# A change to a kernel

A Trainium2 kernel in Tile for eight cores. Each change is traced through the code before it is run; then its result is given, and at the end why.

## The inputs

From the reference program:

~~~python
kernel_name = 'mk_seq_postln_d1_jaxref_r4_88f30e'
~~~

The reference program's inputs, by name, type and shape, before any split over the cores:

~~~text
L0_attn_x: bfloat16 [16, 512, 256]
L0_attn_qkv_w: bfloat16 [768, 256]
L0_attn_proj_w: bfloat16 [256, 256]
L0_attn_proj_b: bfloat16 [256]
L0_attn_slopes: bfloat16 [16]
L0_ffn_routing_W: bfloat16 [8, 256]
L0_ffn_expert_bias: bfloat16 [8]
L0_ffn_sW1: bfloat16 [256, 128]
L0_ffn_sb1: bfloat16 [128]
L0_ffn_sW2: bfloat16 [128, 256]
L0_ffn_sb2: bfloat16 [256]
L0_ffn_rW1: bfloat16 [8, 256, 128]
L0_ffn_rb1: bfloat16 [8, 128]
L0_ffn_rW2: bfloat16 [8, 128, 256]
L0_ffn_rb2: bfloat16 [8, 256]
~~~

## The kernel

This version passes the check below. Parts that the changes do not touch are left out, as marked.

~~~python
import ml_dtypes
import numpy as np
from concourse import bass, mybir
from concourse.bass import MemoryType
BF = mybir.dt.bfloat16
F32 = mybir.dt.float32
U32 = mybir.dt.uint32
ACT = mybir.ActivationFunctionType
ALU = mybir.AluOpType
AX = mybir.AxisListType
EXP_SET = "natural_log_exp_and_others"
SILU_SET = "silu_and_others"
GROUPS = [(0, 6), (6, 5), (11, 5)]
GROUP_OF = [g for g, (_, n) in enumerate(GROUPS) for _ in range(n)]
HALF = 64
# ... lines 16 to 18 left out
def _constants():
    bf = ml_dtypes.bfloat16
    ident = np.eye(128, dtype=np.float32)
    inv = (1.0 / 10000.0 ** (np.arange(0, 16, 2, dtype=np.float32) / np.float32(16))).astype(np.float32)
    ang = (np.arange(512, dtype=np.float32)[:, None] * inv[None, :]).astype(np.float32)
    sin = np.tile(np.sin(ang).T, (8, 1))
    cos = np.tile(np.cos(ang).T, (16, 1))
    sin = np.concatenate([sin, -sin], axis=0)
    dist = np.minimum(np.arange(128)[:, None] - np.arange(128)[None, :], 0).astype(np.float32)
# ... lines 28 to 30 left out
    for g0, n in GROUPS:
        for i in range(n):
            for half in (0, HALF):
                hmask[half + i * 8 : half + i * 8 + 8, g0 + i] = 1.0
    k = np.arange(512)
    krow = np.zeros((16, 512), np.float32)
    krow[0] = k % 128
    krow[1] = k // 128 * 128
    krow[2:11] = 1.0
    qrow = np.zeros((16, 512), np.float32)
    qrow[0:2] = 1.0
    for i in range(9):
        qrow[2 + i] = -(2.0**i) * (k >> i & 1)
    ind = np.zeros((8, 8, 256), np.float32)
    for e in range(8):
        ind[e, e, :] = 1.0
    pack = lambda *a: np.ascontiguousarray(np.concatenate(a, axis=1).astype(bf))
    return (
        pack(ident),
        pack(cos, sin),
        pack(dist, hmask, amask),
# ... lines 52 to 57 stand in the diff
    out = outs[0]
    consts = [nc.inline_tensor(a, name=f"const{i}") for i, a in enumerate(_constants())]
    groups = [list(range(8))]
    with (
        tc.tile_pool(name="const", bufs=1) as cp,
# ... lines 63 to 69 stand in the diff
        tc.tile_pool(name="po", bufs=1, space=MemoryType.PSUM) as ps_o,
        nc.allow_low_precision(reason="bf16 activations"),
        tc.manual_schedule(
            engines={
                mybir.EngineType.PE,
                mybir.EngineType.Activation,
                mybir.EngineType.DVE,
                mybir.EngineType.Pool,
            }
        ),
    ):
        ident_t = cp.tile([128, 128], BF, name="ident")
        ident = ident_t[:]
        nc.sync.dma_start(out=ident, in_=consts[0][:, :])
        xs = bp.tile([128, 8, 256], BF, name="xs")
        xv = x_in[:, :, :].flatten_outer_dims().rearrange("(t p) c -> p t c", p=128)
        nc.scalar.dma_start(out=xs[:, 0:4, :], in_=xv[:, 0:4, :])
        wn = bp.tile([128, 6, 256], BF, name="wn")
        wv = ins["L0_attn_qkv_w"][:, :].rearrange("(t p) c -> p t c", p=128)
        nc.sync.dma_start(out=wn[:, 0:4:2, :], in_=wv[:, 0:4:2, :])
# ... lines 90 to 93 left out
        dist, hmask, amask = dm[:, 0:128], dm[:, 128:144], dm[:, 144:160]
        slb = cp.tile([128, 16], BF, name="slb")
        nc.scalar.dma_start(out=slb[:], in_=ins["L0_attn_slopes"][:].unsqueeze(0).to_broadcast([128, 16]))
        kt = bp.tile([128, 2, 2, 3, 512], BF, name="kt")
        qg = bp.tile([128, 2, 3, 512], BF, name="qg")
        kq = consts[3][:, :].rearrange("r (t n) -> r t n", t=3)
        for v in range(2):
            nc.gpsimd.dma_start(
                out=kt[KR:128, v, :, :, :].rearrange("p b g n -> p (b g) n"),
                in_=kq[:, v : v + 1, :].to_broadcast([16, 6, 512]),
            )
        nc.gpsimd.dma_start(
            out=qg[KR:128, :, :, :].rearrange("p b g n -> p (b g) n"), in_=kq[:, 2:3, :].to_broadcast([16, 6, 512])
# ... lines 107 to 109 left out
        nc.sync.dma_start(out=xs[:, 4:8, :], in_=xv[:, 4:8, :])
        pwn = bp.tile([128, 2, 256], BF, name="pwn")
        nc.sync.dma_start(out=pwn[:], in_=ins["L0_attn_proj_w"][:, :].rearrange("(t p) c -> p t c", p=128))
        pbb = bp.tile([128, 256], BF, name="pbb")
        nc.sync.dma_start(out=pbb[:], in_=ins["L0_attn_proj_b"][:].unsqueeze(0).to_broadcast([128, 256]))
# ... lines 115 to 117 left out
        nc.sync.dma_start(out=ebb[:], in_=ins["L0_ffn_expert_bias"][:].unsqueeze(0).to_broadcast([128, 8]))
        w1 = bp.tile([128, 9, 2, 128], BF, name="w1")
        for e in range(8):
            nc.sync.dma_start(out=w1[:, e, :, :], in_=ins["L0_ffn_rW1"][e, :, :].rearrange("(t p) h -> p t h", p=128))
        nc.sync.dma_start(out=w1[:, 8, :, :], in_=ins["L0_ffn_sW1"][:, :].rearrange("(t p) h -> p t h", p=128))
        w2 = bp.tile([128, 9, 256], BF, name="w2")
        nc.sync.dma_start(out=w2[:, 0:8, :], in_=ins["L0_ffn_rW2"][:, :, :].rearrange("e h d -> h e d"))
        nc.sync.dma_start(out=w2[:, 8, :], in_=ins["L0_ffn_sW2"][:, :])
        ind = cp.tile([8, 8, 256], BF, name="ind")
        nc.sync.dma_start(out=ind[:], in_=consts[4][:, :].rearrange("e (a n) -> e a n", a=8))
        b1n = cp.tile([9, 128], BF, name="b1n")
        nc.sync.dma_start(out=b1n[0:8, :], in_=ins["L0_ffn_rb1"][:, :])
        nc.sync.dma_start(out=b1n[8:9, :], in_=ins["L0_ffn_sb1"][:].unsqueeze(0))
        b2 = cp.tile([9, 256], BF, name="b2")
        nc.sync.dma_start(out=b2[0:8, :], in_=ins["L0_ffn_rb2"][:, :])
        nc.sync.dma_start(out=b2[8:9, :], in_=ins["L0_ffn_sb2"][:].unsqueeze(0))
        nc.scalar.preload_act_table_set(EXP_SET)
        qm = bp.tile([128, 16, 1024], BF, name="qm")
        warm = cp.tile([128, 512], BF, name="warm")
        nc.vector.memset(warm[:], 0.0)
        wg = bp.tile([128, 2, 2, 3, 128], BF, name="wg")
        nc.vector.memset(wg[:].rearrange("p a c g n -> p (a c g n)").bitcast(U32), 0)
        sl8 = cp.tile([128, 16], F32, name="sl8")
        nc.vector.tensor_scalar(sl8[:], slb[:], 8.0, None, op0=ALU.mult)
        sv = cp.tile([128, 16], F32, name="sv")
        nc.vector.scalar_tensor_tensor(sv[:], slb[:], 32.0, amask, op0=ALU.mult, op1=ALU.mult)
        nc.vector.tensor_add(sv[:], sv[:], hmask)
        edec = bp.tile([128, 16, 128], BF, name="edec")
        vt = bp.tile([128, 8, 16, 17], BF, name="vt")
        nc.gpsimd.memset(vt[:, :, :, 16:17], 1.0)
        xT = bp.tile([128, 2, 2, 512], BF, name="xT")
        vpT = bp.tile([128, 2, 2, 256], BF, name="vpT")
        wps = ps_h.tile([128, 512], F32, name="h")
        for i in range(9):
            nc.tensor.matmul(wps[:], lhsT=warm[:, 0:128], rhs=warm[:], start=True, stop=True)
        def cchunk(t, cc):
            return t[:, cc * 128 : (cc + 1) * 128]
        def copy(engine, dst, src):
            if engine == "act":
                nc.scalar.copy(dst, src)
            elif engine == "pool":
                nc.gpsimd.tensor_copy(dst, src)
            else:
                nc.vector.tensor_copy(dst, src)
        def w_rows(g, t, heads, first, engines):
            g0, n = GROUPS[g]
            lo, hi = heads
            for which in range(2):
                src = t[:, which, :, (lo - first) * 16 : (hi - first) * 16].rearrange(
                    "p c (h a d) -> p c h a d", a=2, d=8
                )
                for half in range(2):
                    dst = wg[:, which, :, g, half * HALF + (lo - g0) * 8 : half * HALF + (hi - g0) * 8]
                    copy(engines[which], dst.rearrange("p c (h d) -> p c h d", d=8), src[:, :, :, half, :])
        def w_pose(half, pool, name):
            t = pool.tile([128, 2, 2, 128], BF, name=name)
            for which in range(2):
# ... lines 175 to 200 stand in the diff
                    lhsT=wg[:, which, cc, g, :],
                    rhs=xT[:, b, cc, lo:hi],
                    start=cc == 0,
# ... lines 204 to 363 stand in the diff
                        nc.tensor.matmul(
                            s[:, i, kb, c0:c1],
                            lhsT=kt[:, biased, b, g, kb * 128 : kb * 128 + 128],
                            rhs=qm[:, h, q0 + c0 : q0 + c1],
                            start=True,
# ... lines 369 to 405 stand in the diff
                            rhs=vt[:, b * 4 + kb, h, :],
# ... lines 407 to 457 stand in the diff
                    nc.tensor.matmul(
                        y[:, t, :],
                        lhsT=osT[:, cc, t * 128 : t * 128 + 128],
                        rhs=vpT[:, 1, cc, :],
# ... lines 462 to 483 stand in the diff
                    nc.tensor.matmul(
                        lg_ps[:, t, :],
                        lhsT=x1T[:, cc, t * 128 : t * 128 + 128],
                        rhs=rwT[:, cc, :],
# ... lines 488 to 531 stand in the diff
                    for i in range(per):
                        for cc in range(2):
                            nc.tensor.matmul(
                                t[:, bank * per + i, :],
                                lhsT=w1[:, e0 + i, cc, :],
                                rhs=x1T[:, cc, :],
# ... lines 538 to 556 stand in the diff
                        lhsT=(g[:, e, :] if e < 8 else hs[:, 8, :])[:, t * 128 : t * 128 + 128],
                        rhs=w2[:, e, :],
# ... lines 559 to 632 stand in the diff
                inc = cc.remote_dma_broadcast_einops(
                    every[:],
                    res[:].rearrange("p t c -> p (t c)"),
                    remote_sem=recv,
                    repeat="R p f -> S p R f",
                )
                cc.wait_inc(recv, inc, acquire=[every[:]])
# ... lines 640 to 681 stand in the diff
~~~

## The check

Each version is built for the chip and then run in the instruction-level simulator with its race detector on. The run must end, and the outputs must be finite and agree with the reference within bounds. A version can fail by a data race, a semaphore race, a deadlock, NaN or inf, wrong values, a read of memory that it has not written, or a refusal by the build. The simulator fills memory that was never written with NaN and refuses most reads of bytes that still belong to an earlier tile. Tile gives a tile its slot at its first write; tiles of one tag take their slots in the order in which the code first writes them, while other ready work may be reordered; a deadlock over slots is found when the kernel is built. The race detector takes semaphore waits and drains, with what follows from them, as order. Queue order serves between TensorE's matmuls and transposes, except in the row-tile case below; on another engine it does not order a compute instruction's write after an earlier compute instruction's read, whatever the distance. It also counts as data races, when nothing orders them, two engines on one PSUM bank and 32-partition quadrant, reads included; two matmuls from different row tiles of one tiling mode into one bank and quadrant; and two Pool instructions in which different Q7 cores both read or both write the same 16 partitions, the cores being counted from each operand's start partition. A wait on an engine's compute instruction covers its earlier compute instructions. Most reads of SBUF or PSUM bytes last written under another tensor's name are refused, padding included.

## Change 1, to the kernel above

~~~diff
--- before.py
+++ after.py
@@ -52,6 +52,79 @@
         pack(np.zeros_like(krow), krow, qrow),
         pack(ind.reshape(8, 2048)),
     )
+class Weave:
+    HOP = 0.2
+    def __init__(self, slots):
+        self.free = dict.fromkeys(("PE", "ACT", "DVE", "POOL", "NONE"), 0.0)
+        self.slots = {name: (count, []) for name, count in slots.items()}
+        self.events = {}
+        self.locks = {}
+        self.threads = []
+        self.now = None
+    def add(self, gen, lead=0.0, at=0.0):
+        self._advance(dict(gen=gen, lead=lead, ready=at, eng=None, handles={}))
+    def _advance(self, th):
+        prev, self.now = self.now, th
+        th["next"] = next(th["gen"], None)
+        self.now = prev
+        if th["next"] is not None and th not in self.threads:
+            self.threads.append(th)
+        elif th["next"] is None and th in self.threads:
+            self.threads.remove(th)
+    def set(self, key, delay=0.0):
+        self.events[key] = self.now["ready"] + delay
+    def release(self, name):
+        self.slots[name][1][self.now["handles"][name].pop(0)] = self.now["ready"]
+    def lock(self, name, value):
+        self.locks[name] = self.now if value else None
+    def _start(self, th):
+        nxt = th["next"]
+        if nxt[0] == "wait":
+            t = self.events.get(nxt[1])
+            return None if t is None else max(t - 100, 0)
+        eng, _, *acquire = nxt
+        start = max(self.free[eng], th["ready"] + (self.HOP if th["eng"] not in (None, eng) else 0.0))
+        for name in acquire:
+            if name in self.slots:
+                count, allocs = self.slots[name]
+                if len(allocs) >= count:
+                    t = allocs[len(allocs) - count]
+                    if t is None:
+                        return None
+                    start = max(start, t + self.HOP)
+            owner = self.locks.get(name)
+            if owner is not None and owner is not th:
+                return None
+        owner = self.locks.get(eng)
+        if owner is not None and owner is not th:
+            return None
+        return start
+    def run(self):
+        while self.threads:
+            best = None
+            for th in self.threads:
+                start = self._start(th)
+                if start is not None and (best is None or start - th["lead"] < best[0]):
+                    best = (start - th["lead"], start, th)
+            assert best is not None, [th["next"] for th in self.threads]
+            _, start, th = best
+            nxt = th["next"]
+            if nxt[0] == "wait":
+                t = self.events[nxt[1]]
+                if t > th["ready"]:
+                    th["ready"], th["eng"] = t, "EVENT"
+            else:
+                eng, dur, *acquire = nxt
+                for name in acquire:
+                    if name in self.slots:
+                        allocs = self.slots[name][1]
+                        th["handles"].setdefault(name, []).append(len(allocs))
+                        allocs.append(None)
+                th["ready"] = start + dur
+                th["eng"] = eng
+                if eng != "NONE":
+                    self.free[eng] = start + dur
+            self._advance(th)
 def kernel(tc, ins, outs):
     nc = tc.nc
     x_in = ins["L0_attn_x"]
@@ -63,7 +136,7 @@
         tc.tile_pool(name="big", bufs=1) as bp,
         tc.tile_pool(name="work", bufs=2) as wp,
         tc.tile_pool(name="dram", bufs=1, space=MemoryType.DRAM) as dp,
-        tc.tile_pool(name="ppool", bufs=5) as pp,
+        tc.tile_pool(name="ppool", bufs=6) as pp,
         tc.tile_pool(name="ps", bufs=2, space=MemoryType.PSUM) as ps_s,
         tc.tile_pool(name="ph", bufs=2, space=MemoryType.PSUM) as ps_h,
         tc.tile_pool(name="py", bufs=1, space=MemoryType.PSUM) as ps_y,
@@ -175,26 +248,31 @@
                 for cc in range(2):
                     nc.tensor.transpose(t[:, which, cc, :], cchunk(wn[:, which * 2 + half, :], cc), ident)
             return t
-        def x_pose(b, engines, pool, name):
+        def x_pose(b, pool, name):
             t = pool.tile([128, 2, 512], BF, name=name)
             for cc in range(2):
                 for i in range(4):
                     nc.tensor.transpose(t[:, cc, i * 128 : i * 128 + 128], cchunk(xs[:, b * 4 + i, :], cc), ident)
-            for cc in range(2):
-                copy(engines[cc], xT[:, b, cc, :], t[:, cc, :])
+            return t
         def vp_pose(a):
             src, base = ((wn, 4), (pwn, 0))[a]
             t = ps_h.tile([128, 2, 256], BF, name="h")
             for cc in range(2):
                 for i in range(2):
                     nc.tensor.transpose(t[:, cc, i * 128 : i * 128 + 128], cchunk(src[:, base + i, :], cc), ident)
-            nc.vector.tensor_copy(vpT[:, a, :, :], t[:])
-        x_pose(0, ("act", "dve"), ps_s, "s")
+            return t
+        x0 = x_pose(0, ps_s, "s")
+        nc.scalar.copy(xT[:, 0, 0, :], x0[:, 0, :])
         w0 = w_pose(0, ps_s, "s")
         w_rows(0, w0, (0, 6), 0, ("dve", "act"))
-        def rope(b, g, which, pool, lo=0, hi=512, early=False):
+        nc.vector.tensor_copy(xT[:, 0, 1, :], x0[:, 1, :])
+        W = Weave(dict(h=2, s=2, y=1, p=6))
+        pe = lambda cols: cols / 1950.0
+        def rope(b, g, which, lo=0, hi=512, early=False):
             w = hi - lo
-            t = (ps_s if early else ps_h).tile([128, 512], F32, name="s" if early else "h")
+            bank = "s" if early else "h"
+            yield ("PE", pe(2 * w), bank)
+            t = (ps_s if early else ps_h).tile([128, 512], F32, name=bank)
             for cc in range(2):
                 nc.tensor.matmul(
                     t[:, 0:w],
@@ -204,160 +282,140 @@
                     stop=cc == 1,
                 )
             src = t
+            d = 0.085 + w * 0.00101
             if early:
+                yield ("ACT", 0.05 + w / 1200)
                 src = wp.tile([128, 512], BF, name="ropein")
                 nc.scalar.copy(src[:, 0:w], t[:, 0:w])
-            yield 1024
+                W.release(bank)
+                d = 0.07 + w * 0.00052
             tmp = wp.tile([128, 2, 512], BF, name="ropetmp")
+            yield ("DVE", d)
             nc.vector.tensor_mul(tmp[0:HALF, 1, 0:w], src[HALF:128, 0:w], cst[HALF:128, 1, lo:hi])
+            yield ("DVE", d)
             nc.vector.tensor_mul(tmp[HALF:128, 1, 0:w], src[0:HALF, 0:w], cst[0:HALF, 1, lo:hi])
+            yield ("DVE", d)
             nc.vector.tensor_mul(tmp[:, 0, 0:w], src[:, 0:w], cst[:, 0, lo:hi])
+            if not early:
+                W.release(bank)
             a0, a1 = tmp[0:KR, 0, 0:w], tmp[0:KR, 1, 0:w]
+            yield ("DVE", 0.15 + w * 0.00052)
             if which == 1:
                 nc.vector.tensor_add(kt[0:KR, 0, b, g, lo:hi], a0, a1)
+                yield ("ACT", 0.5) if early else ("POOL", 0.55)
                 copy("act" if early else "pool", kt[0:KR, 1, b, g, lo:hi], kt[0:KR, 0, b, g, lo:hi])
+                W.set(("k", b, g))
             else:
                 nc.vector.tensor_add(qg[0:KR, b, g, lo:hi], a0, a1)
-            yield 0
-        def qmask(b, h, lo=0, hi=512):
-            nc.vector.tensor_scalar(
-                qm[:, h, b * 512 + lo : b * 512 + hi],
-                qg[:, b, GROUP_OF[h], lo:hi],
-                sv[:, h : h + 1],
-                None,
-                op0=ALU.mult,
-            )
-        def decay(h):
-            nc.scalar.activation(edec[:, h, :], dist, ACT.Exp, scale=sl8[:, h : h + 1])
-        def group(b, g):
-            yield from rope(b, g, 0, ps_h)
-            yield from rope(b, g, 1, ps_h)
-            g0, n = GROUPS[g]
-            for h in range(g0, g0 + n):
-                qmask(b, h)
-                if b == 0:
-                    decay(h)
-                if (h - g0) % 2:
-                    yield 0
-            done.add((b, 0, g))
-            done.add((b, 2, g))
-        def vproj(b, pair):
-            t = ps_h.tile([128, 2, 256], F32, name="h")
-            for i in range(2):
-                tok = pair * 2 + i
-                for cc in range(2):
-                    nc.tensor.matmul(
-                        t[:, i, :],
-                        lhsT=xT[:, b, cc, tok * 128 : tok * 128 + 128],
-                        rhs=vpT[:, 0, cc, :],
-                        start=cc == 0,
-                        stop=cc == 1,
+                for h in range(GROUPS[g][0], sum(GROUPS[g])):
+                    yield ("DVE", 0.14 + w * 0.00025)
+                    nc.vector.tensor_scalar(
+                        qm[:, h, b * 512 + lo : b * 512 + hi], qg[:, b, g, lo:hi], sv[:, h : h + 1], None, op0=ALU.mult
                     )
-            nc.vector.tensor_copy(
-                vt[:, b * 4 + pair * 2 : b * 4 + pair * 2 + 2, :, 0:16],
-                t[:].rearrange("p t (h d) -> p t h d", h=16),
-            )
-        def run(gen):
-            for _ in gen:
-                pass
-        first = [rope(0, 0, 1, None, early=True), rope(0, 0, 0, None, 0, 256, early=True)]
-        for f in first + first:
-            next(f)
-        for i in range(16):
-            nc.tensor.matmul(wps[:], lhsT=warm[:, 0:128], rhs=warm[:], start=True, stop=True)
-        for h in range(2):
-            qmask(0, h, 0, 256)
-        for h in range(3):
-            decay(h)
+                    for j0 in range(lo // 128, hi // 128):
+                        W.set(("q", b, j0, h))
+        def decays(h0, h1):
+            for h in range(h0, h1):
+                yield ("ACT", 0.29)
+                nc.scalar.activation(edec[:, h, :], dist, ACT.Exp, scale=sl8[:, h : h + 1])
+                W.set(("e", h))
+        def vproj(b):
+            yield ("wait", "vpT")
+            for pair in range(2):
+                yield ("PE", pe(1024), "h")
+                t = ps_h.tile([128, 2, 256], F32, name="h")
+                for i in range(2):
+                    tok = pair * 2 + i
+                    for cc in range(2):
+                        nc.tensor.matmul(
+                            t[:, i, :],
+                            lhsT=xT[:, b, cc, tok * 128 : tok * 128 + 128],
+                            rhs=vpT[:, 0, cc, :],
+                            start=cc == 0,
+                            stop=cc == 1,
+                        )
+                yield ("DVE", 0.6)
+                nc.vector.tensor_copy(
+                    vt[:, b * 4 + pair * 2 : b * 4 + pair * 2 + 2, :, 0:16],
+                    t[:].rearrange("p t (h d) -> p t h d", h=16),
+                )
+                W.release("h")
+            W.set(("v", b))
+        def vp_thread(a):
+            yield ("PE", pe(512), "h")
+            t = vp_pose(a)
+            yield ("DVE", 0.33)
+            nc.vector.tensor_copy(vpT[:, a, :, :], t[:])
+            W.release("h")
+            W.set(("vpT", "pT")[a])
+        def w_thread():
+            for half, moves in ((1, ((1, (8, 11), 8), (2, (11, 16), 8))), (0, ((1, (6, 8), 0),))):
+                yield ("PE", pe(512), "h")
+                t = w_pose(half, ps_h, "h")
+                for g, heads, first in moves:
+                    yield ("DVE", 0.45)
+                    w_rows(g, t, heads, first, ("dve", "dve"))
+                W.release("h")
+                W.set(("w", half))
+        def x_thread(b):
+            yield ("PE", pe(1024), "h")
+            t = x_pose(b, ps_h, "h")
+            for cc in range(2):
+                yield ("DVE", 0.33)
+                nc.vector.tensor_copy(xT[:, b, cc, :], t[:, cc, :])
+            W.release("h")
+            W.set(("x", b))
         rwT = cp.tile([128, 2, 8], BF, name="rwT")
         b1T = cp.tile([128, 9], F32, name="b1T")
         xb = bp.tile([128, 8, 256], BF, name="xb")
-        def small_pose():
+        def small_thread():
+            yield ("PE", 0.2, "h")
             t = ps_h.tile([128, 512], BF, name="h")
             for cc in range(2):
                 nc.tensor.transpose(t[:, cc * 8 : cc * 8 + 8], cchunk(rwn[:], cc), ident[0:8, 0:8])
             nc.tensor.transpose(t[:, 16:25], b1n[:], ident[0:9, 0:9])
+            yield ("DVE", 0.2)
             nc.vector.tensor_copy(rwT[:], t[:, 0:16].rearrange("p (c e) -> p c e", c=2))
             nc.vector.tensor_copy(b1T[:], t[:, 16:25])
-        done = set()
-        def startup():
-            for h in range(2, 6):
-                qmask(0, h, 0, 256)
-            done.add((0, 0, 0))
-            yield 0
-            vp_pose(0)
-            yield 512
-            for pair in range(2):
-                vproj(0, pair)
-                yield 1024
-            done.add(("v", 0))
-            decay(3)
-            yield 0
-            decay(4)
-            yield 0
-            decay(5)
-            yield from rope(0, 0, 0, None, 256, 512)
-            for h in range(6):
-                qmask(0, h, 256, 512)
-                if h % 2:
-                    yield 0
-            done.add((0, 2, 0))
-            w1_ = w_pose(1, ps_h, "h")
-            w_rows(1, w1_, (8, 11), 8, ("dve", "dve"))
-            w_rows(2, w1_, (11, 16), 8, ("dve", "dve"))
-            yield 512
-            w0_ = w_pose(0, ps_h, "h")
-            w_rows(1, w0_, (6, 8), 0, ("dve", "dve"))
-            yield 512
-            yield from group(0, 1)
-            yield from group(0, 2)
-            x_pose(1, ("dve", "dve"), ps_h, "h")
-            yield 1024
-            yield from group(1, 0)
-            vp_pose(1)
-            yield 512
-            small_pose()
-            yield 100
-            done.add("small")
-            for t in range(8):
-                nc.gpsimd.tensor_add(xb[:, t, :], xs[:, t, :], pbb[:])
-                if t % 2:
-                    yield 0
-            done.add("xb")
-            for pair in range(2):
-                vproj(1, pair)
-                yield 1024
-            done.add(("v", 1))
-            yield from group(1, 1)
-            yield from group(1, 2)
-        prep = startup()
-        def need(key):
-            spent = 0
-            while key not in done:
-                c = next(prep, None)
-                assert key in done or c is not None, key
-                spent += c or 0
-            return spent
+            W.release("h")
+            W.set("small")
+            for i in range(8):
+                yield ("POOL", 0.62)
+                nc.gpsimd.tensor_add(xb[:, i, :], xs[:, i, :], pbb[:])
+            W.set("xb")
+        def first_q():
+            yield from rope(0, 0, 0, 0, 256, early=True)
+        def later(*gens):
+            for g in gens:
+                yield from g
+        def after(keys, gen):
+            for key in keys:
+                yield ("wait", key)
+            yield from gen
         units = [(0, 0, 2), (0, 2, 2), (1, 0, 2), (1, 2, 1), (1, 3, 1)]
         tiles = []
         for g0, n in GROUPS:
             tiles += [(u, h) for u in range(2) for h in range(g0, g0 + n)]
         for u in range(2, len(units)):
             tiles += [(u, h) for h in range(0, 16, 2 // units[u][2])]
-        p_tiles = {}
-        pv_tiles = {}
         o_tiles = {}
-        finished = []
         flushes = []
         pv_bank = ps_o.tile([128, 2, 2, 6, 17], F32, name="o")
-        def scores(n):
+        def tile_thread(n):
             u, h0 = tiles[n]
             b, j0, w = units[u]
             q0 = b * 512 + j0 * 128
-            W = w * 128
-            s = ps_s.tile([128, 2 // w, 4, W], F32, name="s")
-            for i in range(2 // w):
-                h = h0 + i
+            QW = w * 128
+            heads = range(h0, h0 + 2 // w)
+            if n:
+                yield ("wait", ("sc", n - 1))
+            for h in heads:
+                yield ("wait", ("k", b, GROUP_OF[h]))
+                for j in range(j0, j0 + w):
+                    yield ("wait", ("q", b, j, h))
+            yield ("PE", 0.55, "s", "window")
+            s = ps_s.tile([128, 2 // w, 4, QW], F32, name="s")
+            for i, h in enumerate(heads):
                 g = GROUP_OF[h]
                 for kb in range(4):
                     def mm(biased, c0, c1):
@@ -369,37 +427,43 @@
                             stop=True,
                         )
                     if kb < j0:
-                        mm(1, 0, W)
+                        mm(1, 0, QW)
                     elif kb == j0:
                         mm(0, 0, 128)
                         if w == 2:
                             mm(1, 128, 256)
                     else:
-                        mm(0, 0, W)
+                        mm(0, 0, QW)
+            W.set(("sc", n))
+            yield ("ACT", 0.9, "p")
             p = pp.tile([128, 1408], BF, name="p")
             nc.scalar.activation(p[:, 0:1024], s[:].rearrange("p i k q -> p (i k q)"), ACT.Exp, scale=0.25)
+            W.release("s")
+            for h in heads:
+                yield ("wait", ("e", h))
+            if n:
+                yield ("wait", ("diag", n - 1))
+            yield ("POOL", 0.62)
             if w == 2:
                 d = p[:, j0 * 256 : j0 * 256 + 768].rearrange("p (a n) -> p a n", a=2)[:, :, 0:128]
                 nc.gpsimd.tensor_mul(d, d, edec[:, h0, :].unsqueeze(1).to_broadcast([128, 2, 128]))
             else:
                 d = p[:, j0 * 128 : j0 * 128 + 1024].rearrange("p (a n) -> p a n", a=2)[:, :, 0:128]
                 nc.gpsimd.tensor_mul(d, d, edec[:, h0 : h0 + 2, :])
-            p_tiles[n] = p
-        def pv(n):
-            u, h0 = tiles[n]
-            b, j0, w = units[u]
-            W = w * 128
-            p = p_tiles.pop(n)
-            for i in range(2 // w):
-                h = h0 + i
+            W.set(("diag", n))
+            if n:
+                yield ("wait", ("pv", n - 1))
+            yield ("wait", ("v", b))
+            for i, h in enumerate(heads):
                 g0, gn = GROUPS[GROUP_OF[h]]
                 hi = h - g0
-                if hi == 0:
-                    pv_tiles[u] = pv_bank[:, len(flushes) % 2]
-                o = pv_tiles[u]
+                if hi == 0 and flushes:
+                    yield ("wait", ("flush", len(flushes) - 1))
+                yield ("PE", 0.2 if w == 2 else 0.1)
+                o = pv_bank[:, len(flushes) % 2]
                 for jq in range(w):
                     for kb in range(4):
-                        c = (i * 4 + kb) * W + jq * 128
+                        c = (i * 4 + kb) * QW + jq * 128
                         nc.tensor.matmul(
                             o[:, jq, hi, :],
                             lhsT=p[:, c : c + 128],
@@ -407,51 +471,69 @@
                             start=kb == 0,
                             stop=kb == 3,
                         )
+                if i == len(heads) - 1:
+                    W.release("p")
+                    W.set(("pv", n))
                 if hi == gn - 1:
-                    if u not in o_tiles:
-                        o_tiles[u] = wp.tile([128, w, 256], BF, name="osb", bufs=3)
-                    r = wp.tile([128, 2, 6], F32, name="rsum")
-                    nc.vector.reciprocal(r[:, 0:w, 0:gn], o[:, 0:w, 0:gn, 16])
-                    nc.vector.tensor_mul(
-                        o_tiles[u][:, :, g0 * 16 : (g0 + gn) * 16].rearrange("p j (h d) -> p j h d", d=16),
-                        o[:, 0:w, 0:gn, 0:16],
-                        r[:, 0:w, 0:gn].unsqueeze(3).to_broadcast([128, w, gn, 16]),
-                    )
+                    k = len(flushes)
                     flushes.append(u)
-                    if h == 15:
-                        finished.append(u)
+                    W.add(flush(k, u, h, o), lead=0.6, at=W.now["ready"] + W.HOP)
+        def flush(k, u, h, o):
+            w = units[u][2]
+            g0, gn = GROUPS[GROUP_OF[h]]
+            if u not in o_tiles:
+                o_tiles[u] = wp.tile([128, w, 256], BF, name="osb", bufs=3)
+            r = wp.tile([128, 2, 6], F32, name="rsum")
+            yield ("DVE", 0.24)
+            nc.vector.reciprocal(r[:, 0:w, 0:gn], o[:, 0:w, 0:gn, 16])
+            yield ("DVE", 0.3)
+            nc.vector.tensor_mul(
+                o_tiles[u][:, :, g0 * 16 : (g0 + gn) * 16].rearrange("p j (h d) -> p j h d", d=16),
+                o[:, 0:w, 0:gn, 0:16],
+                r[:, 0:w, 0:gn].unsqueeze(3).to_broadcast([128, w, gn, 16]),
+            )
+            W.set(("flush", k))
+            if h == 15:
+                W.add(post(u, u == len(units) - 1), lead=0.1 - 0.02 * u, at=W.now["ready"] + W.HOP)
         eps = cp.tile([128, 1], F32, name="eps")
-        nc.vector.memset(eps[:], 1e-5)
-        def layernorm_stats(y, w, tag):
+        nc.gpsimd.memset(eps[:], 1e-5)
+        cTs = bp.tile([9, 5, 256], BF, name="cT")
+        nc.gpsimd.memset(cTs[:], 1.0)
+        def ln_stats(y, w, tag):
             mv = wp.tile([128, w, 2], F32, name="mv" + tag)
             for t in range(w):
+                yield ("DVE", 0.45)
                 stats = wp.tile([128, 6], F32, name="bst" + tag)
                 nc.vector.bn_stats(stats[:], y[:, t, :])
                 nc.vector.bn_aggr(mv[:, t, :], stats[:])
-            return mv
-        def layernorm_rstd(mv, w, tag):
+            yield ("ACT", 0.5)
             rstd = wp.tile([128, w], F32, name="rstd" + tag)
             nc.scalar.activation(rstd[:], mv[:, :, 1], ACT.Ln, bias=eps[:])
             nc.scalar.activation(rstd[:], rstd[:], ACT.Exp, scale=-0.5)
-            return rstd
-        def layernorm_apply(dst, y, mv, rstd, w):
-            for t in range(w):
+            return mv, rstd
+        def ln_apply(dst, y, w, mv, rstd):
+            for t in range(w):
+                yield ("DVE", 0.45)
                 nc.vector.tensor_scalar(
                     dst[:, t, :], y[:, t, :], mv[:, t, 0:1], rstd[:, t : t + 1], op0=ALU.subtract, op1=ALU.mult
                 )
-        lock = []
-        def post(u, tail=False):
+        def post(u, tail):
             b, j0, w = units[u]
-            W = w * 128
+            T = w * 128
             t0 = b * 4 + j0
             osb = o_tiles[u]
-            ot = ps_h.tile([128, 2, W], BF, name="h")
+            for key in ("small", "xb", "pT"):
+                yield ("wait", key)
+            yield ("PE", pe(2 * T), "h")
+            ot = ps_h.tile([128, 2, T], BF, name="h")
             for cc in range(2):
                 for t in range(w):
                     nc.tensor.transpose(ot[:, cc, t * 128 : t * 128 + 128], cchunk(osb[:, t, :], cc), ident)
-            osT = wp.tile([128, 2, W], BF, name="osT")
+            yield ("DVE", 0.08 + T * 0.001)
+            osT = wp.tile([128, 2, T], BF, name="osT")
             nc.vector.tensor_copy(osT[:], ot[:])
-            yield W * 2
+            W.release("h")
+            yield ("PE", pe(4 * T), "h")
             y = ps_h.tile([128, w, 256], F32, name="h")
             for t in range(w):
                 for cc in range(2):
@@ -462,22 +544,43 @@
                         start=cc == 0,
                         stop=cc == 1,
                     )
+            yield ("DVE", 0.1 + T * 0.002)
             ya = wp.tile([128, w, 256], F32, name="ya")
             nc.vector.tensor_add(ya[:], y[:], xb[:, t0 : t0 + w, :])
-            mv = layernorm_stats(ya, w, "a")
-            yield W * 4
-            rstd = layernorm_rstd(mv, w, "a")
-            yield 0
+            W.release("h")
+            mv, rstd = yield from ln_stats(ya, w, "a")
             x1 = wp.tile([128, w, 256], BF, name="x1")
-            layernorm_apply(x1, ya, mv, rstd, w)
-            yield 0
-            xt = ps_h.tile([128, 2, W], BF, name="h")
+            yield from ln_apply(x1, ya, w, mv, rstd)
+            yield ("PE", pe(2 * T), "h")
+            xt = ps_h.tile([128, 2, T], BF, name="h")
             for cc in range(2):
                 for t in range(w):
                     nc.tensor.transpose(xt[:, cc, t * 128 : t * 128 + 128], cchunk(x1[:, t, :], cc), ident)
-            x1T = wp.tile([128, 2, W], BF, name="x1T")
+            yield ("DVE", 0.08 + T * 0.001)
+            x1T = wp.tile([128, 2, T], BF, name="x1T")
             nc.vector.tensor_copy(x1T[:], xt[:])
-            yield W * 2
+            W.release("h")
+            ctx = dict(
+                u=u,
+                w=w,
+                T=T,
+                tail=tail,
+                x1=x1,
+                x1T=x1T,
+                hs=wp.tile([128, 9, T], BF, name="hs"),
+                g=wp.tile([128, 8, T], BF, name="g"),
+            )
+            if tail:
+                W.add(hidden(ctx), lead=W.now["lead"], at=W.now["ready"])
+            yield from route(ctx)
+            W.set(("cw", u))
+            if not tail:
+                yield from hidden(ctx)
+            yield ("PE", 0.3)
+            yield from ffn(ctx)
+        def route(c):
+            u, w, T, x1T = c["u"], c["w"], c["T"], c["x1T"]
+            yield ("PE", 0.1, "h")
             lg_ps = ps_h.tile([128, w, 8], F32, name="h")
             for t in range(w):
                 for cc in range(2):
@@ -488,44 +591,71 @@
                         start=cc == 0,
                         stop=cc == 1,
                     )
+            yield ("DVE", 0.45)
             lg = wp.tile([128, w, 8], F32, name="lg")
             nc.vector.tensor_add(lg[:], lg_ps[:], ebb[:].unsqueeze(1).to_broadcast([128, w, 8]))
+            W.release("h")
             ab = wp.tile([128, w, 8], F32, name="ab")
             nc.vector.scalar_tensor_tensor(ab[:], lg[:], -1.0, lg[:], op0=ALU.mult, op1=ALU.min)
             mx = wp.tile([128, w, 8], F32, name="mx")
             for t in range(w):
                 nc.vector.max(mx[:, t, :], lg[:, t, :])
-            yield 100
+            yield ("ACT", 0.4)
             sp = wp.tile([128, w, 8], F32, name="sp")
             nc.scalar.activation(sp[:], ab[:], ACT.Exp)
             nc.scalar.activation(sp[:], sp[:], ACT.Ln, bias=1.0)
-            yield 0
+            yield ("DVE", 0.1)
             nc.vector.scalar_tensor_tensor(sp[:], lg[:], 0.0, sp[:], op0=ALU.max, op1=ALU.add)
-            yield 0
+            yield ("ACT", 0.4)
             av = wp.tile([128, w, 8], F32, name="av")
             nc.scalar.activation(av[:], sp[:], ACT.Ln)
             nc.scalar.activation(av[:], av[:], ACT.Exp, scale=0.5)
-            yield 0
+            W.set(("routed", u))
+            yield ("DVE", 0.28)
             cw = wp.tile([128, w, 8], BF, name="cw")
             for t in range(w):
                 nc.vector.scalar_tensor_tensor(
                     cw[:, t, :], lg[:, t, :], mx[:, t, 1:2], av[:, t, :], op0=ALU.is_ge, op1=ALU.mult
                 )
-            yield 0
-            E = 1024 // W
-            hs = wp.tile([128, 9, W], BF, name="hs")
-            g = wp.tile([128, 8, W], BF, name="g")
-            cwb = wp.tile([128, 8, W], BF, name="cwb")
-            wide = {}
-            def hidden(part):
-                wide[part] = t = ps_s.tile([128, E, W], F32, name="s")
-                per = E // 2
+            c["cw"] = cw
+            yield ("PE", 0.15, "h")
+            ct_ps = ps_h.tile([8, T], BF, name="h")
+            for t in range(w):
+                nc.tensor.transpose(ct_ps[:, t * 128 : t * 128 + 128], cw[:, t, :], ident)
+            yield ("DVE", 0.2)
+            cT = c["cT"] = cTs[:, u, 0:T]
+            nc.vector.tensor_copy(cT[0:8, :], ct_ps[:])
+            W.release("h")
+            if not c["tail"]:
+                cwb = c["cwb"] = wp.tile([128, 8, T], BF, name="cwb")
+                cd = dp.tile([8, T], BF, name=f"cd{u}")
+                nc.sync.dma_start(out=cd[:], in_=cT[0:8, :])
+                nc.sync.dma_start(
+                    out=cwb[:].rearrange("p e n -> p (e n)"),
+                    in_=cd[:].flatten().unsqueeze(0).to_broadcast([128, 8 * T]),
+                )
+                W.set(("cwb", u), 5.5)
+        def hidden(c):
+            u, w, T, x1T, hs = c["u"], c["w"], c["T"], c["x1T"], c["hs"]
+            E = c["E"] = 1024 // T
+            per = E // 2
+            c["wide"] = wide = {}
+            W.add(silus(c), lead=0.5, at=W.now["ready"])
+            for part in range(8 // E):
+                if part == 0:
+                    yield ("PE", pe(1024), "s", "window")
+                    W.lock("window", 8 // E > 1)
+                else:
+                    yield ("PE", pe(1024), "s")
+                wide[part] = t = ps_s.tile([128, E, T], F32, name="s")
                 for bank in range(2):
                     e0 = part * E + bank * per
+                    if bank:
+                        yield ("PE", pe(512 + 2 * 512))
                     nc.tensor.matmul(
                         t[:, bank * per : bank * per + per, :],
                         lhsT=b1n[0:8, :],
-                        rhs=ind[:, e0 : e0 + per, 0:W],
+                        rhs=ind[:, e0 : e0 + per, 0:T],
                         start=True,
                         stop=False,
                     )
@@ -538,19 +668,82 @@
                                 start=False,
                                 stop=i == per - 1 and cc == 1,
                             )
-            def hidden_shared():
-                wide["s"] = t = ps_h.tile([128, W], F32, name="h")
-                for cc in range(2):
-                    nc.tensor.matmul(t[:], lhsT=w1[:, 8, cc, :], rhs=x1T[:, cc, :], start=cc == 0, stop=cc == 1)
-            def silu(part):
+                c["s", part] = W.now["handles"]["s"].pop(0)
+                if part == 8 // E - 1:
+                    W.lock("window", False)
+                W.set(("hid", u, part))
+            yield ("PE", pe(2 * T), "h")
+            wide["s"] = t = ps_h.tile([128, T], F32, name="h")
+            for cc in range(2):
+                nc.tensor.matmul(t[:], lhsT=w1[:, 8, cc, :], rhs=x1T[:, cc, :], start=cc == 0, stop=cc == 1)
+            c["s", "s"] = W.now["handles"]["h"].pop(0)
+            W.set(("hid", u, "s"))
+        def silus(c):
+            u, T, hs, E = c["u"], c["T"], c["hs"], c["E"]
+            if c["tail"]:
+                yield ("wait", ("routed", u))
+            yield ("wait", ("hid", u, 0))
+            for part in range(8 // E):
+                if part:
+                    yield ("wait", ("hid", u, part))
+                yield ("ACT", 0.9 if part else 2.2)
+                if part == 0:
+                    W.lock("ACT", True)
+                    nc.scalar.preload_act_table_set(SILU_SET)
                 nc.scalar.activation(
                     hs[:, part * E : part * E + E, :].rearrange("p e n -> p (e n)"),
-                    wide[part][:].rearrange("p e n -> p (e n)"),
+                    c["wide"][part][:].rearrange("p e n -> p (e n)"),
                     ACT.Silu,
                 )
-            def weigh(part, weights):
-                nc.vector.tensor_mul(g[:, part * E : part * E + E, :], hs[:, part * E : part * E + E, :], weights)
-            def second(e):
+                W.slots["s"][1][c["s", part]] = W.now["ready"]
+                W.set(("silu", u, part))
+            yield ("wait", ("hid", u, "s"))
+            yield ("ACT", 0.36 + 1.3)
+            nc.scalar.activation(hs[:, 8, :], c["wide"]["s"][:], ACT.Silu, bias=b1T[:, 8:9])
+            W.slots["h"][1][c["s", "s"]] = W.now["ready"]
+            nc.scalar.preload_act_table_set(EXP_SET)
+            W.lock("ACT", False)
+            W.set(("silu", u, "s"))
+        def weigh(c, part, weights):
+            E = c["E"]
+            nc.vector.tensor_mul(
+                c["g"][:, part * E : part * E + E, :], c["hs"][:, part * E : part * E + E, :], weights
+            )
+        def ffn(c):
+            u, w, T, E = c["u"], c["w"], c["T"], c["E"]
+            b, j0, _ = units[u]
+            g, hs = c["g"], c["hs"]
+            for part in range(8 // E):
+                yield ("wait", ("silu", u, part))
+                if c["tail"]:
+                    yield ("PE", pe(1024), "s")
+                    t = ps_s.tile([128, E, T], F32, name="s")
+                    for e in range(E):
+                        for k in range(w):
+                            nc.tensor.matmul(
+                                t[:, e, k * 128 : k * 128 + 128],
+                                lhsT=c["cw"][:, k, part * E + e : part * E + e + 1].to_broadcast([128, 128]),
+                                rhs=ident,
+                                start=True,
+                                stop=True,
+                            )
+                    yield ("DVE", 1.14)
+                    weigh(c, part, t[:])
+                    W.release("s")
+                else:
+                    yield ("wait", ("cwb", u))
+                    yield ("DVE", 0.6)
+                    weigh(c, part, c["cwb"][:, part * E : part * E + E, :])
+            yield ("wait", ("silu", u, "s"))
+            yield ("PE", pe(4 * T), "y")
+            y = ps_y.tile([128, w, 256], F32, name="y")
+            nc.tensor.matmul(y[:], lhsT=ident, rhs=c["x1"][:], start=True, stop=False)
+            for t in range(w):
+                nc.tensor.matmul(
+                    y[:, t, :], lhsT=c["cT"][:, t * 128 : t * 128 + 128], rhs=b2[:], start=False, stop=False
+                )
+            for e in [8, 0, 1, 2, 3, 4, 5, 6, 7]:
+                yield ("PE", pe(2 * T))
                 for t in range(w):
                     nc.tensor.matmul(
                         y[:, t, :],
@@ -559,74 +752,11 @@
                         start=False,
                         stop=e == 7 and t == w - 1,
                     )
-            parts = range(8 // E)
-            if tail:
-                for part in parts:
-                    hidden(part)
-                hidden_shared()
-            ct_ps = ps_h.tile([8, W], BF, name="h")
-            for t in range(w):
-                nc.tensor.transpose(ct_ps[:, t * 128 : t * 128 + 128], cw[:, t, :], ident)
-            cT = wp.tile([9, W], BF, name="cT")
-            nc.vector.memset(cT[:], 1.0)
-            nc.vector.tensor_copy(cT[0:8, :], ct_ps[:])
-            if not tail:
-                cd = dp.tile([8, W], BF, name=f"cd{u}")
-                nc.sync.dma_start(out=cd[:], in_=cT[0:8, :])
-                nc.sync.dma_start(
-                    out=cwb[:].rearrange("p e n -> p (e n)"),
-                    in_=cd[:].flatten().unsqueeze(0).to_broadcast([128, 8 * W]),
-                )
-                yield W
-                for part in parts:
-                    hidden(part)
-                hidden_shared()
-            nc.scalar.preload_act_table_set(SILU_SET)
-            for part in parts:
-                silu(part)
-            nc.scalar.activation(hs[:, 8, :], wide["s"][:], ACT.Silu, bias=b1T[:, 8:9])
-            nc.scalar.preload_act_table_set(EXP_SET)
-            yield W * 18 + 2048
-            while lock:
-                yield 0
-            lock.append(u)
-            y = ps_y.tile([128, w, 256], F32, name="y")
-            nc.tensor.matmul(y[:], lhsT=ident, rhs=x1[:], start=True, stop=False)
-            for t in range(w):
-                nc.tensor.matmul(
-                    y[:, t, :], lhsT=cT[:, t * 128 : t * 128 + 128], rhs=b2[:], start=False, stop=False
-                )
-            yield W * 4
-            if tail:
-                for part in parts:
-                    t = ps_s.tile([128, E, W], F32, name="s")
-                    for e in range(E):
-                        for k in range(w):
-                            nc.tensor.matmul(
-                                t[:, e, k * 128 : k * 128 + 128],
-                                lhsT=cw[:, k, part * E + e : part * E + e + 1].to_broadcast([128, 128]),
-                                rhs=ident,
-                                start=True,
-                                stop=True,
-                            )
-                    weigh(part, t[:])
-            else:
-                for part in parts:
-                    weigh(part, cwb[:, part * E : part * E + E, :])
-                yield 0
-            step = 3 if w == 1 else 2
-            for i, e in enumerate([8, 0, 1, 2, 3, 4, 5, 6, 7]):
-                second(e)
-                if i % step == step - 1:
-                    yield step * w * 256
-            mv = layernorm_stats(y, w, "b")
-            yield 0
-            rstd = layernorm_rstd(mv, w, "b")
-            yield 0
+            mv, rstd = yield from ln_stats(y, w, "b")
             res = wp.tile([128, w, 256], BF, name="res")
-            layernorm_apply(res, y, mv, rstd, w)
-            lock.clear()
-            yield 0
+            yield from ln_apply(res, y, w, mv, rstd)
+            W.release("y")
+            yield ("POOL", 0.3)
             every = bp.tile([128, 8, w * 256], BF, name=f"every{u}")
             with tc.collective(replica_groups=groups, shared_outs=[every[:]], sems=1) as cc:
                 (recv,) = cc.sems
@@ -640,42 +770,23 @@
             for t in range(w):
                 ov = out[:, :, :].rearrange("(r b) (j p) c -> b j p r c", b=2, p=128)[b, j0 + t]
                 nc.sync.dma_start(out=ov, in_=every[:, :, t * 256 : t * 256 + 256])
-            yield 0
-        LAG = 2
-        N = len(tiles)
-        posts = []
-        credit = 0
-        def step(f):
-            c = next(f, None)
-            if c is None:
-                posts.remove(f)
-                return 0
-            return c
-        def after(n):
-            pv(n)
-            while finished:
-                need("small")
-                need("xb")
-                u = finished.pop(0)
-                posts.append(post(u, u == len(units) - 1))
-        for n in range(N):
-            u, h = tiles[n]
-            b, j0, w = units[u]
-            if n >= 2:
-                credit -= need((b, min(j0, 2), GROUP_OF[h + 2 // w - 1]))
-            scores(n)
-            credit = min(credit + (700 if n < 30 else 1300), 2000)
-            for _ in range(2):
-                if credit > 0:
-                    credit -= next(prep, 0)
-            for f in list(posts):
-                if credit > 0:
-                    credit -= step(f)
-            if n >= LAG:
-                need(("v", units[tiles[n - LAG][0]][0]))
-                after(n - LAG)
-        for n in range(N - LAG, N):
-            after(n)
-        while posts:
-            for f in list(posts):
-                step(f)
+        W.slots["s"][1].extend([0.0, 0.0])
+        W.slots["h"][1].extend([0.0])
+        W.add(rope(0, 0, 1, early=True), lead=0.5)
+        W.add(first_q(), lead=0.45)
+        W.add(decays(0, 16), lead=-3.0, at=0.0)
+        W.add(later(vp_thread(0), vproj(0)), lead=0.3, at=4.0)
+        W.add(after([("k", 0, 0)], rope(0, 0, 0, 256, 512)), lead=0.2)
+        W.add(w_thread(), lead=0.2, at=6.0)
+        for g in (1, 2):
+            for which in (1, 0):
+                W.add(after([("w", 0)], rope(0, g, which)), lead=0.2 - g * 0.05)
+        W.add(x_thread(1), lead=0.0, at=12.0)
+        for g in range(3):
+            for which in (1, 0):
+                W.add(after([("x", 1)], rope(1, g, which)), lead=-g * 0.1)
+        W.add(later(vp_thread(1), small_thread()), lead=0.0, at=16.0)
+        W.add(after([("x", 1)], vproj(1)), lead=-0.05)
+        for n in range(len(tiles)):
+            W.add(tile_thread(n), lead=0.5)
+        W.run()
~~~

### Trace

1. Hunks in order.
- `class Weave`: a Python-only list scheduler; it fixes emission order and emits nothing itself.
- `ppool` goes from `bufs=5` to 6, +2816 bytes per partition.
- `x_pose` and `vp_pose` now return PSUM tiles, and the copies move to the callers.
- `rope`, `decays`, `vproj`, `vp_thread`, `w_thread`, `x_thread` and `small_thread` become threads. They touch tags `s`, `h`, `ropein`, `ropetmp`.
- `tile_thread` and `flush` replace `scores` and `pv`. They touch `s`, `p`, `pv_bank`, `osb`, `rsum`.
- `eps` moves to Pool. `cTs` [9,5,256] replaces the rotating `cT`.
- `post`, `route`, `hidden`, `silus` and `ffn` replace one generator. They touch `h`, `s`, `y` and the `wp` tags.
- The driver seeds the `s` and `h` lists, adds the threads and calls `W.run()`.

2. Space. The PSUM pools are unchanged: `s` tiles are 1024 fp32, two banks each, two of them (4); `h` 2; `y` 1; `o` 2*2*6*17*4 = 1632 bytes (1). The total is 8. In SBUF, `ppool` adds 2816 and `cTs` adds 2560, against a removed 2*512 for `cT`. The large printed tiles (`qm` 32 KiB, `every*` 32 KiB, `p` 16.5 KiB, `kt` 12 KiB, work tags about 47 KiB, the rest) come to roughly 196 KiB against the 208 KiB the Trainium skill's SBUF page gives as usable. The gap is well above 5 KiB.

3. Does the slot count in `Weave` keep at most `count` tiles live? Allocation m needs `allocs[len(allocs) - count]` to be non-None, that is, allocation m-count released. By induction all older ones are released too. `release` runs in the generator after the last reader is emitted: in `rope`, `W.release(bank)` follows the ACT copy (early) or the third multiply. Seeds: `x0` and `w0` are the two `s` tiles, `extend([0.0, 0.0])`; `wps` is the one `h` tile, `extend([0.0])`. Both initial `s` tiles have every reader emitted before the run starts, the last being `nc.vector.tensor_copy(xT[:, 0, 1, :], x0[:, 1, :])`. PSUM slots and `p` (6) therefore cannot form a cycle through program order.

4. Is `W.now` right when a thread adds another? `add` calls `_advance`, which saves `prev`, runs the new generator to its first yield, and restores. Slots are taken in `run`, after that first yield. In `hidden`, `c["E"]` is set before `W.add(silus(c))` reads it. The handles of the hidden tiles are popped to `c["s", part]` and `c["s", "s"]`, and `silus` marks those indices released. In a non-tail post `route` has already released its `h` handles, so `pop(0)` takes the right one.

5. Inputs of the first scores tile. Tile 0 waits `("k",0,0)`, `("q",0,0,0)`, `("q",0,1,0)`. `first_q` covers columns 0 to 256 and sets j 0 and 1; `rope(0, 0, 0, 256, 512)` later sets j 2 and 3. `wg` group 0 comes from `w_rows(0, w0, ...)`, emitted earlier. Groups 1 and 2 in batch 0 wait `("w", 0)`, set after half 1 (heads 8 to 16) and half 0 (heads 6, 7).

6. Batch 1 ropes wait only `("x",1)`, not `("w",0)`. Could `rope(1,1,...)` read zeroed `wg`? `w_thread` is added at 6.0 with lead 0.2, and its two transposes and three moves need about 2 us. `x_thread(1)` starts at 12.0 with lead 0, and the batch 1 ropes follow it with leads of 0 and below. The selection takes the least `start - lead`, so the earlier work is emitted first unless an `h` slot is held for microseconds. The `h` holders are released by short DVE operations. This closes on timing, not on an event.

7. PV and flush. `pv` order is chained by `("wait", ("pv", n - 1))`. At `hi == 0` the thread waits `("flush", len(flushes) - 1)`, so group k's writes are emitted after flush k-1 has read the bank; Tile orders the PE write against the DVE read of one tensor. In the one-block units tile (10,11) crosses a group: head 10 appends to `flushes`, then head 11 has `hi == 0` and waits for that flush. Each four-matmul group finishes before another `start=True` clears the bank's bits, as the Trainium skill's PSUM page requires. At the last tile, head 15 adds `flush`, which adds the tail `post`.

8. `cTs`: `nc.gpsimd.memset(cTs[:], 1.0)` writes all 9 rows; DVE then writes rows 0 to 8 exclusive of `cTs[:, u, 0:T]`. Row 8 stays 1.0 for the `b2` row. Each unit owns its index u (0 to 4). The matmul reads `c["cT"][:, t*128 : ...]`, 9 partitions against `b2` of 9. Legal, and written first. `eps` by Pool memset into SBUF is legal, and its ACT reader depends on it through Tile.

9. `wp` tags (two slots) are not counted by `Weave`. Can three be live? `ropetmp` lives from the first multiply to the add; apart from the early ropes, which use `s`, two ropes at most hold `h`, so a third live tile of theirs needs a rope stalled between its third multiply and its add while two others start. Leads fall in order 0.2, 0.15, 0.1, 0, -0.1, -0.2, and higher leads also get `h` first, so a stalled low rope meeting two nested higher ones does not arise in the ordinary flow. For posts, units 2, 3, 4 end at tiles 47, 55, 63. Unit 4's `x1` comes 16 tiles of at least 0.9 us later plus the ACT locks, about 19 to 24 us after unit 2's, while unit 2's `x1` is held for about 12 us (route, 5.5 for `cwb`, weigh). Units 0, 1, 2 have similar or larger spacing. `osb` has three slots: unit 3 needs unit 0's transposes emitted, long past. The margin exists but is not enforced.

10. Could the `ACT` lock stop `W.run`? `silus` locks ACT after part 0. Part 1 needs the `s` slot of the last tile before the window, which needs that tile's Exp on ACT. That Exp was ready before part 0's matmuls, with equal lead 0.5 and an earlier place in `threads`; the comparison is strict `<`, so a tie goes to the tile. It would lose only if its `p` slot were still held. `p` is released by PV six tiles back, needing Pool 0.62 and PE per tile against ACT 0.9, so `p` is normally free. The window lock keeps other tiles from taking `s` between parts. Units 3 and 4 have E = 8, a single part, so no second slot. Shared hidden needs `h`, which DVE frees without ACT, except where another unit's shared hidden tile holds the slot.

11. Activation sets. `preload_act_table_set(SILU_SET)` and `EXP_SET` bracket the Silu calls, and the lock keeps every other ACT emission out. In the tail, `silus` first waits `("routed", u)`, so route's ACT work precedes the lock; `ffn` reaches ACT only after `("silu", u, "s")`.

12. `ffn`. `y` starts with the identity matmul over the bank, and the rest accumulate with `start=False`; `y` is one slot, released after `ln_apply`. The hidden banks each start once with `b1n`, then accumulate; the yield between banks lets other PE work in, but into other banks. `weigh` has at most one PSUM input. No printed line leaves a width `W` behind: `QW` and `T` replace it. The DRAM round trip through `cd{u}` is ordered by Tile.

13. Weighing. No certain fault follows. The riskiest accesses are the uncounted `wp` tiles in interleaved posts and ropes (a build deadlock if three are live) and the ACT lock around two-part hidden layers. The first closes on lead order and unit spacing, the second on the tile's earlier place in the strict `<` comparison. The forecast is a pass, with deadlock as the main alternative.

Verdict before the run: it passes the check (chance of passing: 70 in 100).

### Result

The version deadlocked.

~~~text
concourse.bass_interp.DeadlockException: Deadlock detected!
Tile osb_1414 (needed by I-1429, InstTensorTensor from kernel.py::490) is waiting for a slot of tag 'osb' (without tag= or offset=, a tile's tag is its name) of pool 'work' (bufs=3); all of that tag's slots are held by osb_1181, osb_541, osb_650.
If the tiles on a line above must be live at the same time, raise bufs= for their tag or give some of them another tag.
Core 0, ins I-1430, InstMatmult from kernel.py::467 deadlocked waiting for instruction I-1429, InstTensorTensor from kernel.py::490 to complete in instruction I-1430
Core 0, ins I-1431, InstMatmult from kernel.py::467 deadlocked waiting for instruction I-1429, InstTensorTensor from kernel.py::490 to complete in instruction I-1431
Core 0, ins I-1431, InstMatmult from kernel.py::467 deadlocked waiting for instruction I-1430, InstMatmult from kernel.py::467 to start in instruction I-1431
Core 0, ins I-1432, InstMatmult from kernel.py::467 deadlocked waiting for instruction I-1431, InstMatmult from kernel.py::467 to start in instruction I-1432
Core 0, ins I-1437, InstMatmult from kernel.py::467 deadlocked waiting for instruction I
~~~

## Trying a fix

Unit 3's first osb tile, osb_1414, needs a fourth slot at I-1429, the multiply in `flush`; osb_541, osb_650 and osb_1181 are those of units 0 to 2. TensorE's next matmul, I-1430, waits for I-1429, so the transposes that would free unit 0's tile come later in queue order. The rest of the message is cut. `Weave` counts no osb slot, and fixed leads let posts fall behind: tiles have 0.5 against at most 0.1 and take PE 0.55 + 0.2 of about 0.9, so a post finds no gap of 0.4; `xb` likewise on Pool. Step 9's spacing does not hold. The repair needs one osb slot per unit, so tiles never wait for posts, and a counted limit on posts, since their other `wp` tags have two slots.

~~~diff
--- before.py
+++ after.py
@@ -267,5 +267,5 @@
         w_rows(0, w0, (0, 6), 0, ("dve", "act"))
         nc.vector.tensor_copy(xT[:, 0, 1, :], x0[:, 1, :])
-        W = Weave(dict(h=2, s=2, y=1, p=6))
+        W = Weave(dict(h=2, s=2, y=1, p=6, post=1))
         pe = lambda cols: cols / 1950.0
         def rope(b, g, which, lo=0, hi=512, early=False):
@@ -483,5 +483,5 @@
             g0, gn = GROUPS[GROUP_OF[h]]
             if u not in o_tiles:
-                o_tiles[u] = wp.tile([128, w, 256], BF, name="osb", bufs=3)
+                o_tiles[u] = wp.tile([128, w, 256], BF, name="osb", bufs=5)
             r = wp.tile([128, 2, 6], F32, name="rsum")
             yield ("DVE", 0.24)
@@ -525,5 +525,5 @@
             for key in ("small", "xb", "pT"):
                 yield ("wait", key)
-            yield ("PE", pe(2 * T), "h")
+            yield ("PE", pe(2 * T), "h", "post")
             ot = ps_h.tile([128, 2, T], BF, name="h")
             for cc in range(2):
@@ -771,4 +771,5 @@
                 ov = out[:, :, :].rearrange("(r b) (j p) c -> b j p r c", b=2, p=128)[b, j0 + t]
                 nc.sync.dma_start(out=ov, in_=every[:, :, t * 256 : t * 256 + 256])
+            W.release("post")
         W.slots["s"][1].extend([0.0, 0.0])
         W.slots["h"][1].extend([0.0])
~~~

Five units now have five osb slots, so no flush waits for a post. One post at a time means a third tile of a post's tag is emitted only after the first one's readers. The two extra slots cost 2 KiB per partition, within the space the trace leaves. The remaining risks are the ACT lock while a tile still holds an `s` slot, and a fault in the post code that the deadlock hid. A pass is likelier than not. Chance of passing: 77 in 100.

The patched version passed the check.

The run bears out the cure for the `osb` deadlock; the patched version was not run on a chip. It does not show that `post=1` is needed beside `bufs=5`, since neither ran alone. "so tiles never wait for posts" holds for `osb` slots only: the ACT and `window` locks and the `s` slots still hold tiles back. `post=1` gives up overlap between posts.

## Why change 1 failed

The deciding rule is in the message: a fourth tile of a tag with three slots cannot be written until the last use of one of the three has run. TensorE runs its instructions here in the order in which `Weave` emits them, and its PV matmul I-1430 waits for the multiply that writes the fourth tile. So a last use on TensorE that would free a slot has to be emitted before that matmul. That unit 0's transposes stand behind it is inferred, since the message is cut before it names them. Before the change the driver's `credit` stepped the open posts between tiles; that paced them but guaranteed no slot either.

On a chip. The build stops while the instructions are being ordered, so no program exists and nothing reaches a chip.

The trace in hindsight. Step 9 went wrong: "`osb` has three slots: unit 3 needs unit 0's transposes emitted, long past." That assumed `post(0)` runs soon after tile 26, when unit 0 ends. Nothing printed enforces it: no event ties `flush` of unit 3 to any `post`, and `osb` is not a `Weave` slot.

The selection rule `start - th["lead"]` should have been applied to what `post` waits for and to its first PE step. Step 9 itself wrote "not enforced" and closed all the same, with spacings that assume posts advance on time.

Step 6 likewise closed on timing alone. Step 3's counting holds, but only for the named tags. Step 13 kept deadlock as the alternative, yet named posts and ropes rather than `osb`. Its "The first closes on lead order and unit spacing" fails for the same reason: the leads are likely what let the posts lag.

The patched version changes both the `osb` slots and the number of posts at once, so whether the other uncounted tags needed a change cannot be read from its run.

To carry over. When a change fixes emission order with its own scheduler, list every rotating tag it does not count. For each, require a counted slot, an event, or enough slots for all the tiles that can be live, so that no use that frees a slot stands behind an instruction that waits for that slot. Check priorities for starvation of the threads that free a slot before closing on estimated times.
